# A change to a kernel

A Trainium2 kernel in Tile. Each change is traced through the code before it is run; then its result is given, and at the end why.

## The inputs

The reference program's inputs, by name, type and shape:

~~~text
L0_attn_u: float32 [2, 1024, 1024]
L0_attn_Lambda_ri: float32 [64, 2]
L0_attn_p_ri: float32 [64, 2]
L0_attn_q_ri: float32 [64, 2]
L0_attn_Vc_ri: float32 [64, 64, 2]
L0_attn_Ct_ri: float32 [1, 64, 2]
L0_attn_Bp: float32 [64, 1]
L0_attn_D: float32 [1]
L0_attn_log_step: float32 [1]
L0_ffn_gate_qweight: int32 [128, 2752]
L0_ffn_gate_scales: float32 [8, 2752]
L0_ffn_gate_qzeros: int32 [8, 344]
L0_ffn_gate_g_idx: int32 [1024]
L0_ffn_up_qweight: int32 [128, 2752]
L0_ffn_up_scales: float32 [8, 2752]
L0_ffn_up_qzeros: int32 [8, 344]
L0_ffn_up_g_idx: int32 [1024]
L0_ffn_down_qweight: int32 [344, 1024]
L0_ffn_down_scales: float32 [21, 1024]
L0_ffn_down_qzeros: int32 [21, 128]
L0_ffn_down_g_idx: int32 [2752]
~~~

## The kernel

This version passes the check below. Parts that the changes do not touch are left out, as marked.

~~~python
import math
from contextlib import ExitStack
import concourse.bass as bass
import concourse.tile as tile
from concourse import mybir
from concourse.masks import make_identity
from concourse._compat import with_exitstack
F32 = mybir.dt.float32
BF16 = mybir.dt.bfloat16
F16 = mybir.dt.float16
I32 = mybir.dt.int32
I8 = mybir.dt.int8
U8 = mybir.dt.uint8
U16 = mybir.dt.uint16
F32R = mybir.dt.float32r
AF = mybir.ActivationFunctionType
ALU = mybir.AluOpType
AX = mybir.AxisListType
ET = mybir.EngineType
PSUM = bass.MemoryType.PSUM
DRAM = bass.MemoryType.DRAM
P = 128
HID = 1024
INTER = 2752
TOK = 2048
TB = 512
NT = TB // P
NC = HID // P
NF = (INTER + P - 1) // P
GK = 8
GD = 21
TW = 6
WIDE = INTER // P
HALF = INTER - WIDE * P
WAVES = [list(range(3 * w, 3 * w + 3)) for w in range(5)] + [[15, 16], [17, 18], [19, 20]]
STEPS = [(w, g) for w in range(len(WAVES)) for g in range(GK)]
NH = HID // 512
EIGHT = 8.0
LIFT = 2.0**20
NST = 64
EPS = 1e-5
# ... lines 42 to 44 left out
ROUND = 12582912.0
def width(f):
    return min(P, INTER - f * P)
# ... lines 48 to 79 left out
):
# ... lines 81 to 83 left out
    const = ctx.enter_context(tc.tile_pool(name="const", bufs=1))
    small = ctx.enter_context(tc.tile_pool(name="small", bufs=2))
    xpool = ctx.enter_context(tc.tile_pool(name="x", bufs=10))
    xtpool = ctx.enter_context(tc.tile_pool(name="xT", bufs=1))
    hpool = ctx.enter_context(tc.tile_pool(name="h", bufs=2 * NF))
    wpool = ctx.enter_context(tc.tile_pool(name="w", bufs=5))
    bpool = ctx.enter_context(tc.tile_pool(name="bytes", bufs=6))
    qpool = ctx.enter_context(tc.tile_pool(name="q", bufs=4))
    gpool = ctx.enter_context(tc.tile_pool(name="g", bufs=3))
    hfpool = ctx.enter_context(tc.tile_pool(name="hf", bufs=3))
    ypool = ctx.enter_context(tc.tile_pool(name="y", bufs=4))
    ppool = ctx.enter_context(tc.tile_pool(name="ps", bufs=1, space=PSUM))
    dpool = ctx.enter_context(tc.tile_pool(name="dram", bufs=1, space=DRAM))
    turn_of = list(range(8))
    held = {}
    def bank(name, hold=False):
        i = next(i for i in turn_of if i not in held.values())
        turn_of.remove(i)
        turn_of.append(i)
        tile_ = ppool.tile([P, 512], F32, tag=f"bank{i}", name=name)
        if hold:
            held[id(tile_)] = i
        return tile_
    def acc(name):
        return bank(name, hold=True)
    def give_back(*tiles):
        for tile_ in tiles:
            i = held.pop(id(tile_))
            turn_of.remove(i)
            turn_of.append(i)
    def t4(name):
        return xpool.tile([P, HID], F32, tag="x", name=name)
    def t2(name, dt=F32):
        return hpool.tile([P, 512], dt, tag="h", name=name)
    ident = const.tile([P, P], F32, tag="ident", name="ident")
    make_identity(nc, ident)
    row_t = const.tile([P, 1], F32, tag="row", name="row_t")
    shift_t = const.tile([P, 1], I32, tag="shift", name="shift_t")
    def in_order_of_writing(f, *engines):
# ... lines 123 to 125 left out
        for e in engines:
            last = next((i for i in reversed(written[:start]) if i.engine == e), None)
            for ins in written[start:]:
                if ins.engine == e:
                    if last is not None:
                        tc.add_manual_dep(
# ... lines 132 to 140 left out
    x = {}
    ln = {}
    def load_x(b, src):
        x[b] = []
        for t in range(NT):
            xt = t4(f"x_{b}_{t}")
            nc.sync.dma_start(xt, src[t])
            x[b].append(xt)
    def rows_of(dram, b):
        return [dram[bass.ds(b * TB + t * P, P), :] for t in range(NT)]
    def moments(b, k):
        for _ in moments_by_tile(b, k):
            pass
    def moments_by_tile(b, k):
        name = f"{b}_{k}"
        stats = small.tile([P, NT, 2, 6], F32, tag="stats", name=f"stats_{name}")
        mv = small.tile([P, NT, 2], F32, tag="mv", name=f"mv_{name}")
        for t in range(NT):
            for i in range(2):
                nc.vector.bn_stats(stats[:, t, i, :], x[b][t][:, bass.ts(i, 512)])
            nc.vector.bn_aggr(mv[:, t, :], stats[:, t, :, :].rearrange("p a s -> p (a s)"))
            yield
        guess(b, k, mv)
    def guess(b, k, mv):
        name = f"{b}_{k}"
        ve = small.tile([P, NT], F32, tag="ve", name=f"ve_{name}")
        nc.vector.tensor_scalar(ve, mv[:, :, 1], EPS, None, ALU.add)
        r = small.tile([P, NT], F32, tag="r", name=f"r_{name}")
        half = small.tile([P, NT], I32, tag="half", name=f"half_{name}")
        nc.vector.tensor_scalar(half, ve.bitcast(I32), 1, None, ALU.logical_shift_right)
        nc.vector.tensor_scalar(
            r.bitcast(I32), half, -1.0, float(0x5F3759DF), ALU.mult, ALU.add
        )
        ln[b] = (mv, ve, r)
    def deviations(b, k, factor=1.0):
        mv, ve, r = ln.pop(b)
        e = small.tile([P, NT], F32, tag="e", name=f"e_{b}_{k}")
        for three in (3.0, 12.0, 768.0):
            nc.vector.tensor_tensor(e, r, r, ALU.mult)
            nc.vector.tensor_tensor(e, e, ve, ALU.mult)
            nc.vector.scalar_tensor_tensor(r, e, three, r, ALU.subtract, ALU.mult)
        nc.vector.tensor_scalar(r, r, -factor / 8192, None, ALU.mult)
        for t in range(NT):
            ln[b, t] = (mv[:, t, 0:1], r[:, t : t + 1], k)
        return r
    def normalized(b, t):
        m, r, k = ln[b, t]
        n = t4(f"xn_{b}_{k}_{t}")
        nc.vector.tensor_scalar(n, x[b][t], m, r, ALU.subtract, ALU.mult)
        return n
    def turned(n, name):
        ps = bank(name)
        for k in range(4):
            nc.tensor.transpose(ps[:, bass.ts(k, P)], n[:, bass.ts(k, P)], ident)
        return ps.rearrange("p (c t) -> p c t", c=4)
    pieces = {}
    def turn(b, t, n, half, by_pool=False):
        k = ln[b, t][2]
        if b not in pieces:
            pieces[b] = [
                xtpool.tile([P, NC, TB], dt, tag=f"xT{w}", name=f"xT{w}_{b}_{k}")
                for w, dt in (("h", F32R), ("l", F16))
            ]
        hi, lo = (a[:, 4 * half : 4 * half + 4, bass.ts(t, P)] for a in pieces[b])
        ps = turned(n, f"pt_{b}_{k}_{t}_{half}")
        if by_pool:
            both = gpool.tile([P, TB], F32, tag="g", name=f"turn_{b}_{k}_{t}_{half}")
            both = both.rearrange("p (c t) -> p c t", c=4)
            nc.scalar.copy(both, ps)
            nc.gpsimd.tensor_copy(hi, both)
            nc.gpsimd.tensor_tensor(lo, both, hi.bitcast(F32), ALU.subtract)
        else:
            nc.scalar.copy(hi, ps)
            nc.vector.tensor_tensor(lo, ps, hi.bitcast(F32), ALU.subtract)
    UNITS = 2 * WIDE + 1
    rat = const.tile([P, UNITS, GK], F32, tag="rat", name="rat")
    ratd = const.tile([P, NC, GD], F32, tag="ratd", name="ratd")
    s_gu = const.tile([P, UNITS, GK], F32, tag="s_gu", name="s_gu")
    s_dn = const.tile([P, NC, GD], F32, tag="s_dn", name="s_dn")
    z_dram = dpool.tile([2 * GK, INTER], I32, tag="z", name="z_dram")
    zd_dram = dpool.tile([GD, HID], I32, tag="zd", name="zd_dram")
    ok = const.tile([P, 8], F32, tag="ok", name="ok")
    flag = const.tile([1, 1], I32, tag="flag", name="flag")
    SEG = 8
    SEGD = 4
    def zero_words(which):
        if which:
            n = HID // 8 // SEGD
            z = t2("zq_1").bitcast(I32)[: GD * SEGD, :n]
            nc.sync.dma_start(z, down_qz.rearrange("g (s n) -> (g s) n", s=SEGD))
            return z
        n = INTER // 8 // SEG
        z = t2("zq_0").bitcast(I32)[:, :n]
        for i, src in enumerate((gate_qz, up_qz)):
            own = slice(GK * SEG * i, GK * SEG * (i + 1))
            nc.scalar.dma_start(z[own], src.rearrange("g (s n) -> (g s) n", s=SEG))
        return z
    def unpacked_zeros(tab, z, zi):
        p, n = z.shape
        for k in range(8):
            nc.vector.tensor_scalar(
                zi.rearrange("p (a k) -> p k a", k=8)[:, k, :],
                z,
                4 * k,
                15,
                ALU.logical_shift_right,
                ALU.bitwise_and,
            )
        nc.vector.tensor_scalar(
            tab.bitcast(U16).rearrange("p (n k) -> p n k", k=2),
            zi.unsqueeze(2).to_broadcast([p, 8 * n, 2]),
            -8.0 * 257,
            120.0 * 257,
            ALU.mult,
            ALU.add,
        )
    def zero_points(which, z):
        p, n = z.shape
        zi, tab = (t2(f"{a}_{which}").bitcast(I32)[:p, : 8 * n] for a in ("zi", "ztab"))
        unpacked_zeros(tab, z, zi)
        dst, seg = (zd_dram, SEGD) if which else (z_dram, SEG)
        nc.sync.dma_start(dst.rearrange("g (s n) -> (g s) n", s=seg), tab)
    def inverse(inv, s, name):
        sq = t2(f"sq_{name}")[:, : s.shape[1]]
        nc.vector.tensor_tensor(sq, s, s, ALU.mult)
        nc.vector.scalar_tensor_tensor(inv, sq, 2.0**-60, s, ALU.is_lt, ALU.add)
        nc.vector.reciprocal(inv, inv)
    def scale_rows(k0, k1, queue=nc.sync):
        n = k1 - k0
        row = t4(f"srow_{k0}") if n > 4 else t2(f"srow_{k0}")
        for m, src in enumerate((gate_s, up_s)):
            queue.dma_start(row[m * GK : (m + 1) * GK, : n * P], src[:, k0 * P : k1 * P])
        if k1 < WIDE:
            return row, None
        half = t2("srow_half")
        for m, src in enumerate((gate_s, up_s)):
            queue.dma_start(half[:GK, m * HALF : (m + 1) * HALF], src[:, WIDE * P :])
        return row, half
    def scales(k0, k1, rows):
        n = k1 - k0
        row, half = rows
        ps = bank(f"ps_s{k0}")
        u0, u1 = 2 * k0, 2 * k1
# ... lines 284 to 287 left out
        if k1 == WIDE:
            nc.tensor.transpose(ps[:, bass.ts(2 * n, GK)], half[:GK, :P], ident[:GK, :GK])
            u1 = UNITS
        s = s_gu[:, u0:u1]
# ... lines 292 to 294 left out
        inverse(inv, flat(s), k0)
        own = rat[:, u0:u1]
        inv = inv.rearrange("p (u g) -> p u g", g=GK)
        nc.vector.tensor_tensor(own[:, :, : GK - 1], s[:, :, : GK - 1], inv[:, :, 1:], ALU.mult)
        nc.vector.tensor_scalar(
            own[:, :, GK - 1 :], s[:, :, GK - 1 :], 1.0 / (EIGHT * LIFT), None, ALU.mult
        )
    def scales_down():
        ps = bank("ps_d")
        for i in range(2):
            row = t2(f"drow_{i}")
            nc.sync.dma_start(row[:GD], down_s[:, bass.ts(i, 512)])
            for k in range(4):
                nc.tensor.transpose(
                    ps[:, bass.ts(4 * i + k, GD)], row[:GD, bass.ts(k, P)], ident[:GD, :GD]
                )
        n = NC * GD
        flat = s_dn.rearrange("p c g -> p (c g)")
        nc.vector.tensor_copy(flat, ps[:, :n])
        inv = t2("inv_d")[:, :n]
        inverse(inv, flat, "d")
        inv = inv.rearrange("p (c g) -> p c g", c=NC)
        nc.vector.tensor_tensor(
            ratd[:, :, : GD - 1], s_dn[:, :, : GD - 1], inv[:, :, 1:], ALU.mult
# ... lines 319 to 322 left out
    def in_range(s, col):
        n = s.shape[1]
        sq = t2(f"rs_{col}")[:, :n]
        nc.vector.tensor_tensor(sq, s, s, ALU.mult)
        for k, (op, lim) in enumerate(((ALU.is_ge, 2.0**-60), (ALU.is_le, 2.0**60))):
            t = t2(f"rg_{col}_{k}")[:, :n]
            nc.vector.tensor_scalar(t, sq, lim, None, op)
            nc.vector.tensor_reduce(ok[:, col + k : col + k + 1], t, AX.X, ALU.min)
    def in_order():
        nc.gpsimd.memset(ok, 1.0)
        in_range(s_gu.rearrange("p u g -> p (u g)"), 0)
        in_range(s_dn.rearrange("p c g -> p (c g)"), 2)
        ix = t4("ix")
        for dst, src, o in ((row_t, c_row, HID - 2), (shift_t.bitcast(F32), c_shift.bitcast(F32), HID - 1)):
            nc.sync.dma_start(ix[:, o : o + 1], src)
            nc.gpsimd.tensor_copy(dst, ix[:, o : o + 1])
# ... lines 339 to 344 left out
        nc.sync.dma_start(raw[full : full + 1, 2, : INTER - full * P], down_idx[full * P :].unsqueeze(0))
        f = t4("ixf")[:32, : 3 * P].rearrange("p (i k) -> p i k", i=3)
        nc.vector.tensor_copy(f, raw)
        nc.vector.tensor_scalar(f, f, float(GD - 1), None, ALU.min)
        want = small.tile([32, 1], F32, tag="want", name="want")
# ... lines 350 to 355 left out
        all_ok = small.tile([P, 1], F32, tag="all_ok", name="all_ok")
        nc.vector.tensor_reduce(all_ok, ok[:, 0:6], AX.X, ALU.min)
        ps = bank("ps_ok")
        nc.tensor.matmul(ps[:1, :1], all_ok, ok[:, 6:7], start=True, stop=True)
        nc.vector.tensor_scalar(flag, ps[:1, :1], P - 0.5, None, ALU.is_lt)
    def units(w):
        got = [2 * f + i for i in range(2) for f in WAVES[w]]
        return got + [2 * WIDE] * (w == len(WAVES) - 1)
    width_of = lambda w: len(units(w)) * P
    w_q = [
        dpool.tile([HID, width_of(w)], I8, tag=f"wq{w}", name=f"wq{w}") for w in range(len(WAVES))
    ]
    wd_q = [dpool.tile([INTER, 512], I8, tag=f"wdq{a}", name=f"wdq{a}") for a in range(NH)]
    def columns(w):
        f0, f1 = WAVES[w][0], WAVES[w][-1] + 1
        got = [(i, f0 * P, f1 * P) for i in range(2)]
        if w == len(WAVES) - 1:
            got += [(i, WIDE * P, INTER) for i in range(2)]
        o = 0
        for i, lo, hi in got:
            yield slice(o, o + hi - lo), i, lo, hi
            o += hi - lo
    first_tile = bpool.tile([P, width_of(0)], I8, tag="b", name="b_0_0")
    minus_128 = const.tile([P, 1], F32, tag="minus_128", name="minus_128")
    packed = {}
    NIBBLES = 0x78787878
    def fetch(w, queues=(nc.sync, nc.sync)):
        raw = t4(f"raw_{w}").bitcast(I32)[:, : width_of(w)]
        for own, i, lo, hi in columns(w):
            queues[i].dma_start(raw[:, own], (gate_qw, up_qw)[i][:, lo:hi])
        packed[w] = [raw, None]
    def fetch_zeros(w):
        z = t4(f"z_{w}").bitcast(I32)[:, : width_of(w)]
        for own, i, lo, hi in columns(w):
            src = z_dram[GK * i : GK * i + GK, lo:hi]
            nc.sync.dma_start(z[:, own], src.unsqueeze(1).to_broadcast([GK, 16, hi - lo]))
        packed[w][1] = z
    def first_zero_words():
        n = width_of(0) // 8
        z = t2("zq_first").bitcast(I32)[:, :n]
        for queue, (own, i, lo, hi) in zip((nc.sync, nc.scalar), columns(0)):
            own = slice(own.start // 8, own.stop // 8)
            src = (gate_qz, up_qz)[i][:, lo // 8 : hi // 8]
            wide = src.unsqueeze(1).to_broadcast([GK, 16, own.stop - own.start])
            queue.dma_start(z[:, own], wide)
        return z
    def first_split(zq):
        n = width_of(0)
        z, zi, even = (t4(f"{a}_w0").bitcast(I32)[:, :n] for a in ("z", "zi", "even"))
        raw = packed.pop(0)[0]
        unpacked_zeros(z, zq, zi)
# ... lines 407 to 411 left out
        nc.vector.tensor_scalar(both, both, 0x8080, None, ALU.bitwise_xor)
        def rest():
            upper = even.bitcast(U16).rearrange("p (n k) -> p n k", k=2)[:, :, 1]
            nc.vector.tensor_scalar(upper, upper, 0x8080, None, ALU.bitwise_xor)
        def dequantize(j):
            q = t2(f"q_0_{j}").bitcast(I8)[:, :n]
            view = lambda a, dt: a.bitcast(dt).rearrange("p (n k) -> p k n", k=4)[:, j // 2, :]
            if j in (0, 2):
                nc.scalar.activation(q, view(even, U8), AF.Identity, bias=minus_128)
            else:
                nc.gpsimd.tensor_copy(q, view(raw if j % 2 else even, I8))
            nc.sync.dma_start(first_tile[j:P:8], q[: P // 8])
            queue = nc.sync if j in (0, 2) else nc.gpsimd
            queue.dma_start(w_q[0].rearrange("(r j) n -> j r n", j=8)[j], q)
        return rest, dequantize
    def signed_bytes(key, raw, even, z):
        view = lambda a: a.bitcast(I8).rearrange("p (n k) -> p k n", k=4)
        packed[key] = view(even), view(raw)
        shifts = (3, ALU.logical_shift_left), (1, ALU.logical_shift_right)
        for part, (n, shift) in zip((even, raw), shifts):
            both = part.bitcast(U16)
            nc.vector.tensor_scalar(part, raw, n, NIBBLES, shift, ALU.bitwise_and)
            yield
            nc.vector.tensor_tensor(both, both, z.bitcast(U16), ALU.add)
            yield
            nc.vector.tensor_scalar(both, both, 0x8080, None, ALU.bitwise_xor)
            yield
    def split(w):
        raw, z = packed[w]
        even = t4(f"even_{w}").bitcast(I32)[:, : width_of(w)]
        return signed_bytes(w, raw, even, z)
    def in_pieces(at, hooks_and_steps, pieces):
        held = {}
        def piece(last):
            def step():
                if not held:
                    held[0] = pieces()
                for _ in held[0]:
                    if not last:
                        break
            in_order_of_writing(step, ET.DVE)
# ... lines 453 to 455 left out
    def dequantize(w, j):
        q = qpool.tile([P, width_of(w)], I8, tag="q", name=f"q_{w}_{j}")
        nc.gpsimd.tensor_copy(q, packed[w][j % 2][:, j // 2, :])
        nc.sync.dma_start(w_q[w].rearrange("(r j) n -> j r n", j=8)[j], q)
        if j == 7:
            packed.pop(w)
    def fetch_down(a, rt):
        n = min(P, INTER // 8 - rt * P)
        cs = bass.ts(a, 512)
        both = t4(f"rawd_{a}_{rt}").bitcast(I32)[:n].rearrange("p (i n) -> p i n", i=2)
        nc.sync.dma_start(both[:, 0], down_qw[rt * P : rt * P + n, cs])
        z = t4(f"zd_{a}_{rt}").bitcast(I32)[:n, :512]
        g0 = 8 * rt
        full = min(8, GD - g0)
        src = zd_dram[g0 : g0 + full, cs]
        nc.sync.dma_start(z[: 16 * full], src.unsqueeze(1).to_broadcast([full, 16, 512]))
        if n > 16 * full:
            rest = n - 16 * full
            nc.sync.dma_start(z[16 * full :], zd_dram[GD - 1 : GD, cs].to_broadcast([rest, 512]))
        packed[a, rt] = (both, z)
    def split_down(a, rt):
        both, z = packed[a, rt]
        return signed_bytes((a, rt), both[:, 0], both[:, 1], z)
    def dequantize_down(a, rt, j):
        src = packed[a, rt][j % 2][:, j // 2, :]
        n = src.shape[0]
        q = qpool.tile([P, 512], I8, tag="q", name=f"qd_{a}_{rt}_{j}")[:n]
        nc.gpsimd.tensor_copy(q, src)
        rows = wd_q[a][8 * P * rt : 8 * P * rt + 8 * n]
        nc.sync.dma_start(rows.rearrange("(r j) n -> j r n", j=8)[j], q)
        if j == 7:
            packed.pop((a, rt))
    def first_weights(up, dn, at):
        for w in range(1, len(WAVES)):
            s0 = (0, 3, 8 * w - 15)[min(w, 3) - 1]
            steps = (0, 1, 2, 2, 3, 3) if w == 1 else range(6)
            in_pieces(at, [(up, s0 + d) for d in steps], lambda w=w: split(w))
            copies = {1: (2, 2, 3, 3, 3, 3, 3, 3), 2: (3, 3, 4, 4, 6, 6, 7, 7)}
# ... lines 494 to 498 left out
        s0 = len(STEPS) - 12
        when = lambda n: (up, s0 + n) if n < 12 else (dn, (5 * (n - 12)) // 6)
        for n in range(6 * 8):
            k, j = divmod(n, 8)
# ... lines 503 to 508 left out
    LOAD, MAKE = 4, 3
    queue = []
    for j in range(TOK // TB * 2):
        queue += [(j, "up", s) for s in range(len(STEPS))]
        queue += [(j, "down", d) for d in range(NH * NF)]
    loaded, made = {}, {}
    def load_bytes(i):
# ... lines 516 to 519 left out
        if stage == "up":
            w, g = STEPS[s]
            loaded[i] = t = bpool.tile([P, width_of(w)], I8, tag="b", name=f"b_{j}_{s}")
# ... lines 523 to 525 left out
        loaded[i] = t = bpool.tile([P, 512], I8, tag="b", name=f"bd_{j}_{s}")
# ... lines 527 to 529 left out
    def make_weights(i):
        j, stage, s = queue[i]
        b = loaded.pop(i)
        made[i] = t = wpool.tile(list(b.shape), F32R, tag="w", name=f"w_{stage}_{j}_{s}")
        if j == 0 and stage == "up" and s > 2 and s % GK in (1, 2, 5):
            nc.scalar.copy(t, b)
        else:
            nc.gpsimd.tensor_copy(t, b)
    at_use = [0]
    def next_weights():
        i = at_use[0]
        at_use[0] += 1
        for k in range(LOAD) if i == 0 else ():
            load_bytes(k)
        for k in range(MAKE) if i == 0 else ():
            make_weights(k)
        if i + LOAD < len(queue):
            load_bytes(i + LOAD)
        if i + MAKE < len(queue):
            make_weights(i + MAKE)
        return made.pop(i)
    h = {}
    def scaled(on_act, dst, src, sc):
        if on_act:
            nc.scalar.activation(dst, src, AF.Copy, scale=sc)
        else:
            nc.vector.tensor_tensor(dst, src, sc.to_broadcast([P, TB]), ALU.mult)
    def gate_up(j, b, hooks):
        hi, lo = pieces[b]
        ps = {}
        for s, (wi, g) in enumerate(STEPS):
# ... lines 561 to 603 left out
    def gated(j, f, pg, pu):
        g = gpool.tile([P, TB], F32, tag="g", name=f"g_{j}_{f}")
        nc.scalar.activation(g, pg, AF.Silu, scale=rat[:, 2 * f, GK - 1 :])
        hf = hfpool.tile([P, TB], F32, tag="hf", name=f"hf_{j}_{f}")
        last = rat[:, 2 * f + 1, GK - 1 :]
        nc.vector.scalar_tensor_tensor(hf, pu, last, g, ALU.mult, ALU.mult)
        hi = hpool.tile([P, TB], F32R, tag="h", name=f"hh_{j}_{f}")
        nc.gpsimd.tensor_copy(hi, hf)
        lo = hpool.tile([P, TB], F32R, tag="h", name=f"hl_{j}_{f}")
        nc.gpsimd.tensor_tensor(lo, hf, hi.bitcast(F32), ALU.subtract)
        h[f] = (hi, lo)
    def gated_half(j, p):
        last = rat[:, 2 * WIDE, GK - 1 :]
        low, high = slice(0, HALF), slice(HALF, P)
        g = gpool.tile([P, TB], F32, tag="g", name=f"g_{j}_half")
        nc.scalar.activation(g[high], p[low], AF.Silu, scale=last[low])
        hf = hfpool.tile([P, TB], F32, tag="hf", name=f"hf_{j}_half")
        nc.vector.scalar_tensor_tensor(hf[high], p[high], last[high], g[high], ALU.mult, ALU.mult)
        both = hpool.tile([P, TB], F32R, tag="h", name=f"hb_{j}")
        nc.vector.tensor_copy(both[high], hf[high])
        nc.vector.tensor_tensor(both[low], hf[high], both[high].bitcast(F32), ALU.subtract)
        h[WIDE] = (both,)
    yT = {}
    def down(j, b, hooks):
        steps = [(a, f) for a in range(NH) for f in range(NF)]
        for d, (a, f) in enumerate(steps):
# ... lines 630 to 634 left out
            for c in range(4):
# ... lines 636 to 647 left out
                elif f == NF - 1:
                    y = ypool.tile([P, TB], F32, tag="y", name=f"y_{j}_{a}_{c}")
# ... lines 650 to 653 left out
    def back(b, a, t):
        ps = bank(f"pb_{b}_{a}_{t}")
        for c in range(4):
            nc.tensor.transpose(ps[:, bass.ts(c, P)], yT[a, c][:, bass.ts(t, P)], ident)
        part = x[b][t][:, bass.ts(a, 512)]
        nc.vector.tensor_tensor(part, part, ps, ALU.add)
    near = const.tile([P, 4, P], F32, tag="near", name="near")
    after = const.tile([P, 4, P], F32, tag="after", name="after")
    ahead = const.tile([P, 4, P], F32, tag="ahead", name="ahead")
    middle = const.tile([P, 2, P], F32, tag="middle", name="middle")
    k_dram = dpool.tile([1, P - 1 + HID], F32, tag="k", name="k_dram")
    s4 = {}
    def s4_poles():
        vc = t4("s4_vc").rearrange("p (c m) -> p c m", c=8)
        free = vc[:, 4:8, :].rearrange("p c m -> p (c m)")
        used = [0]
        def tiny(n=1, dt=F32):
            used[0] += n
            return free[:, used[0] - n : used[0]].bitcast(dt)
# ... lines 673 to 714 left out
        halves = [slice(0, 512), slice(512, HID)]
        for own in halves:
# ... lines 717 to 722 left out
        for own in halves:
# ... lines 724 to 733 left out
        for own in halves:
# ... lines 735 to 771 left out
        def tiny(n):
            used[0] += n
            return work[:, used[0] - n : used[0]]
        half = tiny(2 * NC).rearrange("p (i c) -> p i c", i=2)
# ... lines 776 to 789 left out
        sums = tiny(8 * NC).rearrange("p (c k) -> p c k", k=8)
# ... lines 791 to 794 left out
        def op(o, l, r, f):
            if o not in tmp:
                tmp[o] = tiny(NC)
            nc.gpsimd.tensor_tensor(tmp[o], l, r, f)
            return tmp[o]
        mul, add, sub = ALU.mult, ALU.add, ALU.subtract
# ... lines 801 to 837 left out
        rest = t2("s4_rest")
# ... lines 839 to 863 left out
    def s4_toeplitz():
# ... lines 865 to 891 left out
        for dst, d in ((after, 3), (ahead, 1)):
            yield
            own = dst[:, 0:3]
            nc.gpsimd.tensor_tensor(own, blocks[:, d : d + 5 : 2], blocks[:, 2:7:2], ALU.subtract)
            yield
            nc.gpsimd.tensor_tensor(dst[:, 3], dst[:, 2], dst[:, 1], ALU.subtract)
            nc.gpsimd.tensor_tensor(dst[:, 2], dst[:, 0], dst[:, 1], ALU.subtract)
        for i in range(2):
            src = blocks[:, 2 + 4 * i]
            nc.gpsimd.tensor_tensor(middle[:, i], src, blocks[:, 4], ALU.subtract)
    def s4_tables():
        yield from s4_poles()
        yield
        yield from s4_roots()
        yield
        yield from s4_response()
        yield
        yield from s4_toeplitz()
    S4_PIECES = 63
    def convolve(b, t, s, name):
        sums = ypool.tile([P, TB], F32, tag="y", name=f"sums_{name}")
        sums = sums.rearrange("p (c t) -> p c t", c=4)
        quad = ypool.tile([P, TB], F32, tag="y", name=f"quad_{name}")
        quad = quad[:, : 2 * P].rearrange("p (c t) -> p c t", c=2)
        nc.gpsimd.tensor_tensor(sums[:, 0:3], s[:, 0:6:2, :], s[:, 1:6:2, :], ALU.add)
        nc.gpsimd.tensor_tensor(quad, s[:, 0:2, :], s[:, 2:4, :], ALU.add)
        nc.gpsimd.tensor_tensor(sums[:, 3], sums[:, 0], sums[:, 1], ALU.add)
        def product(dst, lhsT, rhs, start=False, stop=False):
            nc.tensor.matmul(dst, lhsT, rhs, start=start, stop=stop, skip_group_check=True)
        for o in range(2):
            if o:
                yield
            own = bank(f"pc_{name}_{o}")
            flat = own.rearrange("p (d m) -> p d m", d=4)
            mine = s[:, 4 * o : 4 * o + 4]
            product(flat[:, 0:2], mine[:, 0], near[:, 0:2], start=True)
            product(flat[:, 1], mine[:, 1], near[:, 0])
            product(flat[:, 2:4], mine[:, 2], near[:, 0:2])
            product(flat[:, 3], mine[:, 3], near[:, 0])
            product(flat[:, 3], mine[:, 0], after[:, 0])
            product(flat[:, 2], mine[:, 1], ahead[:, 0], stop=(o == 0))
            both = bank(f"pb_{name}_{o}")
            if o == 0:
                product(both[:, :P], sums[:, 0], near[:, 2], start=True, stop=True)
            else:
                for y in range(2):
                    product(flat[:, 2 * y + 1], s[:, 2 - 2 * y], after[:, 2 + y])
                    product(flat[:, 2 * y], s[:, 3 - 2 * y], ahead[:, 2 + y], stop=(y == 1))
                twice = both.rearrange("p (y m) -> p y m", y=4)
                product(twice[:, 0], sums[:, 1], middle[:, 0], start=True)
                product(twice[:, 1], sums[:, 0], middle[:, 1])
                product(twice[:, 1], sums[:, 2], near[:, 2])
                for y in range(2):
                    product(twice[:, y], sums[:, 3], near[:, 3])
                product(twice[:, 3], quad[:, 0], after[:, 1])
                product(twice[:, 2], quad[:, 1], ahead[:, 1], stop=True)
            part = x[b][t][:, bass.ts(o, 512)]
            nc.vector.tensor_tensor(part, part, own, ALU.add)
            part = part.rearrange("p (y h m) -> p y h m", y=2, h=2)
            if o == 0:
                part = part[:, 1]
                add = both[:, :P].unsqueeze(1).to_broadcast([P, 2, P])
                nc.vector.tensor_tensor(part, part, add, ALU.add)
            else:
                add = twice[:, 0:2].unsqueeze(2).to_broadcast([P, 2, 2, P])
                nc.vector.tensor_tensor(part, part, add, ALU.add)
                add = twice[:, 2:4].unsqueeze(1).to_broadcast([P, 2, 2, P])
                nc.vector.tensor_tensor(part, part, add, ALU.add)
    def turn_whole(n, name):
        s = t4(name).rearrange("p (c t) -> p c t", c=NC)
        for half in range(2):
            ps = turned(n[:, bass.ts(half, 512)], f"{name}_{half}")
            dst = s[:, 4 * half : 4 * half + 4, :]
            if half:
                nc.vector.tensor_copy(dst, ps)
            else:
                nc.scalar.copy(dst, ps)
        return s
    def general():
        w_f = [
            dpool.tile([P, 2, NC, width(f)], F32, tag=f"wf{f}", name=f"wf{f}") for f in range(NF)
        ]
        wd_f = [dpool.tile([width(f), HID], F32, tag=f"wdf{f}", name=f"wdf{f}") for f in range(NF)]
        def one_hot(dst, idx_dram, n, groups, packed, name):
            raw = t4(f"ix_{name}")
            i = raw[:, :n].bitcast(I32)
            nc.sync.dma_start(i, idx_dram.partition_broadcast(P))
            f = t4(f"if_{name}")[:, :n]
            nc.vector.tensor_copy(f, i)
            neg = raw[:, :n]
# ... lines 982 to 984 left out
            if packed:
                f = f.rearrange("p (r j) -> p j r", j=NC)
                dst = dst.rearrange("p (j r) -> p j r", j=NC)
            nc.vector.tensor_scalar(dst, f, row_t, None, ALU.is_equal)
        def gather_table(dst, s_dram, z_dram, groups, n, name):
            s = t4(f"s_{name}")[:, :n]
            nc.gpsimd.memset(s, 0.0)
            for k in range(3):
# ... lines 993 to 1003 left out
            for k in range(1, 3):
                for lo in range(k, 3):
                    rows = slice(32 * lo, 32 * lo + 32)
                    nc.vector.tensor_tensor(s[rows, :], s[rows, :], dst[rows, :], ALU.subtract)
                    nc.vector.tensor_copy(dst[rows, :], s[rows, :])
        def table(s_dram, z_dram, groups, n, name):
            tab = t2(f"tab_{name}").bitcast(BF16)
            gather_table(tab[:, :n], s_dram, z_dram, groups, n, name)
            return tab
        def weights(part, lhsT_of, rhs_of, n, parts, name):
            view = lambda ps: ps[: part.shape[0], : n * parts]
            for what, rows, op in (("z", slice(96, P), ALU.subtract), ("s", slice(0, 96), ALU.mult)):
                ps = bank(f"p{what}_{name}")
                for k in range(parts):
                    lhsT = lhsT_of(k)[rows]
                    nc.tensor.matmul(
                        ps[: lhsT.shape[1], k * n : (k + 1) * n],
                        lhsT,
                        rhs_of(k)[rows],
                        start=True,
                        stop=True,
                    )
                src = part.bitcast(I32) if what == "z" else part
                nc.vector.tensor_tensor(part, src, view(ps), op)
        oh = []
        for i, ix in enumerate((gate_idx, up_idx)):
            o = t2(f"oh_{i}").bitcast(BF16)
            one_hot(o, ix, HID, GK, True, f"{i}")
            oh.append(o)
        for f in range(NF):
            m = width(f)
# ... lines 1035 to 1042 left out
            for i, src in enumerate((gate_qw, up_qw)):
                qw = t2(f"qw_{f}_{i}").bitcast(I32)[:, :m]
                nc.sync.dma_start(qw, src[:, f * P : f * P + m])
                for a in range(2):
# ... lines 1047 to 1066 left out
                    )
        table_d = table(down_s, down_qz, GD, HID, "d")
        ohd = []
        for c0 in range(0, INTER, HID):
            n = min(HID, INTER - c0)
            o = t2(f"ohd_{c0}").bitcast(BF16)
            one_hot(o[:, :n], down_idx[c0 : c0 + n], n, GD, False, f"d{c0}")
            ohd.append(o)
        for f in range(NF):
            m = width(f)
            wd = t4(f"wd1_{f}")
            wi = wd.bitcast(I32)[:m]
            for k in range(8):
# ... lines 1080 to 1083 left out
            for nh in range(2):
                weights(
                    wd[:m, bass.ts(nh, 512)],
                    lambda k: ohd[f // NC][:, bass.ts(f % NC, P)][:, :m],
                    lambda k: table_d[:, bass.ts(nh, 512)],
                    512,
# ... lines 1090 to 1093 left out
        def packed_rows(n, t, xt, name):
            for half in range(2):
                ps = bank(f"{name}_{t}_{half}")
                for k in range(4):
                    src = n.rearrange("p (r j) -> p j r", j=NC)[:, 4 * half + k, :]
                    nc.tensor.transpose(ps[:, bass.ts(k, P)], src, ident)
                for k in range(4):
                    nc.vector.tensor_copy(xt[4 * half + k][:, bass.ts(t, P)], ps[:, bass.ts(k, P)])
        def feed_forward(b, k):
            moments(b, k)
            deviations(b, k)
            xt = [t2(f"xt_{b}_{k}_{c}") for c in range(NC)]
            for t in range(NT):
                packed_rows(normalized(b, t), t, xt, f"pp_{b}_{k}")
            hs = []
            for f in range(NF):
                m = width(f)
                got = []
                for i in range(2):
                    ps = bank(f"pf_{b}_{k}_{f}_{i}")
                    for a in range(2):
# ... lines 1115 to 1117 left out
                        for j in range(4):
                            c = 4 * a + j
                            nc.tensor.matmul(
                                ps[:m], w[:, j, :], xt[c], start=(c == 0), stop=(c == NC - 1)
                            )
                    got.append(ps)
                g = gpool.tile([P, TB], F32, tag="g", name=f"gf_{b}_{k}_{f}")
                nc.scalar.activation(g[:m], got[0][:m], AF.Silu)
                hf = t2(f"hf_{b}_{k}_{f}")
                nc.vector.tensor_tensor(hf[:m], g[:m], got[1][:m], ALU.mult)
                hs.append(hf)
            for t0 in range(0, NT, 2):
                ps = {(t, nh): bank(f"pd_{b}_{k}_{t}_{nh}") for t in (t0, t0 + 1) for nh in range(2)}
                for f in range(NF):
                    m = width(f)
                    wd = t4(f"wdl_{b}_{k}_{t0}_{f}")
                    nc.sync.dma_start(wd[:m], wd_f[f])
                    for (t, nh), p in ps.items():
# ... lines 1136 to 1145 left out
        for _ in s4_tables():
            pass
        for b in range(TOK // TB):
            load_x(b, rows_of(u, b))
            feed_forward(b, 1)
            moments(b, 2)
            deviations(b, 2)
            for t in range(NT):
                s = turn_whole(normalized(b, t), f"gt_{b}_{t}")
                for _ in convolve(b, t, s, f"g{b}_{t}"):
# ... lines 1156 to 1160 left out
    x_dram = [dpool.tile([P, HID], F32, tag=f"xs{t}", name=f"xs{t}") for t in range(TOK // P)]
    saved = lambda b: x_dram[b * NT : (b + 1) * NT]
    JOBS = [(0, 1), (1, 1), (0, 3), (1, 3), (2, 1), (3, 1), (2, 3), (3, 3)]
    def fast():
        for j, (b, k) in enumerate(JOBS):
            prev = JOBS[j - 1] if j else None
            after = JOBS[j + 1] if j + 1 < len(JOBS) else None
            up, dn = {}, {}
            def at(hooks, s, f):
                hooks.setdefault(s, []).append(f)
            if prev:
                pb, pk = prev
                for t in range(NT):
                    at(up, t, lambda t=t: back(pb, 1, t))
                if pk == 1:
                    late = 34 if j == 1 else 0
                    at(up, 4, lambda: moments(pb, 2))
                    at(up, 5, lambda: deviations(pb, 2))
                    s4x, s4n = {}, {}
                    def norm(t):
                        s4n[t] = normalized(pb, t)
                    def swap(t):
                        s4x[t] = turn_whole(s4n.pop(t), f"st_{pb}_{t}")
                    parts = {}
                    def conv(t):
                        parts[t] = convolve(pb, t, s4x.pop(t), f"{pb}_{t}")
                        next(parts[t])
                    for t in range(NT):
                        at(up, late + 8 + 4 * t, lambda t=t: norm(t))
                        at(up, late + 10 + 4 * t, lambda t=t: swap(t))
                        at(up, late + 12 + 4 * t, lambda t=t: conv(t))
                        at(up, late + 13 + 4 * t, lambda t=t: next(parts[t], None))
                    at(up, late + 27, lambda: moments(pb, 3))
                    at(up, late + 28, lambda: deviations(pb, 3, LIFT))
                    def save():
                        for t, dst in enumerate(saved(pb)):
                            nc.sync.dma_start(dst, x[pb][t])
                    at(up, late + 28, save)
                else:
                    def store():
                        for t, dst in enumerate(rows_of(out, pb)):
                            nc.sync.dma_start(dst, x[pb][t])
                        x.pop(pb)
                    at(up, 4, store)
            if j == 0:
                rows = {3: srow_next}
                for first_use, s, k0, k1 in ((5, 0, 3, 9), (14, 6, 9, 15), (30, 11, 15, WIDE)):
                    if k0 > 3:
                        load = lambda k0=k0, k1=k1: rows.update({k0: scale_rows(k0, k1)})
                        at(up, s, lambda load=load: in_order_of_writing(load, ET.SP))
                    at(up, first_use, lambda k0=k0, k1=k1: scales(k0, k1, rows.pop(k0)))
                at(up, 40, scales_down)
                zeros = lambda: zero_points(1, zeros_down)
                at(up, 12, lambda: in_order_of_writing(zeros, ET.DVE, ET.SP))
                for c in range(2, NC):
                    more = lambda c=c: rows_by_chunk(c)
                    at(up, c - 2, lambda more=more: in_order_of_writing(more, *STARTING))
                first_weights(up, dn, at)
            if j == 1:
                tables = s4_tables()
                for i in range(S4_PIECES):
                    piece = lambda: in_order_of_writing(lambda: next(tables, None), ET.DVE)
                    at(up, 1 + 42 * i // S4_PIECES, piece)
            if j == 2:
                at(up, 30, in_order)
            if after:
                ab, ak = after
                if ak == 1:
                    at(up, 55 if j == 0 else 6, lambda: load_x(ab, rows_of(u, ab)))
                    if j == 0:
                        steps = [(dn, d) for d in range(3, 8)]
                        in_pieces(at, steps, lambda: moments_by_tile(ab, 1))
                        newton = lambda: deviations(ab, 1, LIFT)
                        at(dn, 8, lambda: in_order_of_writing(newton, ET.DVE))
                    else:
                        both = lambda: moments(ab, 1)
                        at(up, 44, lambda: in_order_of_writing(both, ET.DVE))
                        at(up, 45, lambda: deviations(ab, 1, LIFT))
                an = {}
                pool = j == 0
                def anorm(t):
                    an[t] = normalized(ab, t)
                o = 9 if j == 0 else 0
                for t in range(NT):
                    at(dn, o + 1 + 4 * t, lambda t=t: anorm(t))
                    at(dn, o + 2 + 4 * t, lambda t=t: turn(ab, t, an[t][:, :512], 0, by_pool=pool))
                    at(dn, o + 4 + 4 * t, lambda t=t: turn(ab, t, an[t][:, 512:], 1, by_pool=pool))
            o, gap = (27, 3) if j == 0 else (21, 4)
            at(dn, o, lambda: load_x(b, rows_of(u, b) if k == 1 else saved(b)))
            for t in range(NT):
                at(dn, o + 5 + gap * t, lambda t=t: back(b, 0, t))
            gate_up(j, b, up)
            down(j, b, dn)
        b = JOBS[-1][0]
        for t, dst in enumerate(rows_of(out, b)):
            back(b, 1, t)
            nc.sync.dma_start(dst, x[b][t])
    STARTING = ET.Activation, ET.DVE, ET.SP
    first = {}
    def first_moments(between):
        stats = small.tile([P, NT, 2, 6], F32, tag="stats", name="stats_0_1")
        mv = small.tile([P, NT, 2], F32, tag="mv", name="mv_0_1")
        scratch = t4("scratch")
        squares = small.tile([P, 2], F32, tag="squares", name="squares")
        for i, t in enumerate((1, 3)):
            mean = mv[:, t, 0:1]
            nc.scalar.activation(scratch, x[0][t], AF.Copy, scale=1.0 / HID, accum_out=mean)
            nc.scalar.activation(
                scratch, x[0][t], AF.Square, bias=mean, scale=-1.0, accum_out=squares[:, i : i + 1]
            )
        for t in (0, 2):
            for i in range(2):
                nc.vector.bn_stats(stats[:, t, i, :], x[0][t][:, bass.ts(i, 512)])
            nc.vector.bn_aggr(mv[:, t, :], stats[:, t, :, :].rearrange("p a s -> p (a s)"))
            between[t]()
        nc.vector.tensor_scalar(mv[:, 1:4:2, 1], squares, 1.0 / HID, None, ALU.mult)
        guess(0, 1, mv)
        return mv, scratch
    def first_rows(t, lo, hi):
        half = lo // 512
        if lo % 512 == 0:
            first[t, half] = t2(f"xn_0_1_{t}_{half}")
        n = first[t, half][:, lo - 512 * half : hi - 512 * half]
        m, r, _ = ln[0, t]
        src = first["x"][t][:, lo:hi]
        if t % 2 or half:
            nc.scalar.activation(n, src, AF.Identity, bias=first["bias"][:, t : t + 1], scale=r)
        else:
            nc.vector.tensor_scalar(n, src, m, r, ALU.subtract, ALU.mult)
    def first_turn(c):
        if c == 0:
            pieces[0] = [
                xtpool.tile([P, NC, TB], dt, tag=f"xT{w}", name=f"xT{w}_0_1")
                for w, dt in (("h", F32R), ("l", F16))
            ]
        hi, lo = (a[:, c, :] for a in pieces[0])
        ps = bank(f"pt_0_1_{c}")
        for t in range(NT):
            src = first[t, c // 4][:, bass.ts(c % 4, P)]
            nc.tensor.transpose(ps[:, bass.ts(t, P)], src, ident)
        if c < 5:
            nc.scalar.copy(hi, ps)
            nc.vector.tensor_tensor(lo, ps, hi.bitcast(F32), ALU.subtract)
        else:
            both = gpool.tile([P, TB], F32, tag="g", name=f"turn_0_1_{c}")
            nc.scalar.copy(both, ps)
            nc.gpsimd.tensor_copy(hi, both)
            nc.gpsimd.tensor_tensor(lo, both, hi.bitcast(F32), ALU.subtract)
    def rows_by_chunk(c):
        if c < 4:
            first_rows(2 * c - 4, 512, HID)
        first_turn(c)
    def keep_warm(n, src=None):
        ps = bank("warm")
        for k in range(n):
            nc.tensor.transpose(ps[:, :P], ident if src is None else src[:, :P], ident)
    def start():
        zq = first_zero_words()
        first["x"] = x[0] = [t4(f"x_0_{t}") for t in range(NT)]
        fetch(0, (nc.sync, nc.scalar))
        for t, src in enumerate(rows_of(u, 0)):
            (nc.sync, nc.scalar)[t % 2].dma_start(x[0][t], src)
        nc.gpsimd.memset(minus_128, -128.0)
        warm = small.tile([P, 1], F32, tag="warm", name="warm")
# ... lines 1325 to 1327 left out
        zeros_down = zero_words(1)
        rest, dequantize_first = first_split(zq)
        for j in (1, 3, 5, 7):
            dequantize_first(j)
        mv, scratch = first_moments({0: rest, 2: lambda: None})
        for j in (4, 6, 0, 2):
            dequantize_first(j)
# ... lines 1335 to 1337 left out
        bias = small.tile([P, NT], F32, tag="bias", name="bias")
        r = deviations(0, 1, LIFT)
        nc.vector.scalar_tensor_tensor(bias, mv[:, :, 0], -1.0, r, ALU.mult, ALU.mult)
        first["bias"] = bias
        for t in range(NT):
            first_rows(t, 0, P)
        zero_points(0, zeros)
# ... lines 1345 to 1352 left out
        for t in (1, 3):
            first_rows(t, 512, HID)
        fetch_zeros(1)
        fetch(2)
# ... lines 1357 to 1365 left out
_INS = [
# ... lines 1367 to 1388 left out
_OUTS = [((2, 1024, 1024), "float32")]
def _constants():
    import numpy as _np
    L = HID
    k = _np.arange(L)
    a = _np.pi * k / L
    rows = _np.stack([_np.sin(a), _np.cos(a)])
    half = _np.stack([_np.cos(a), _np.sin(a)]).reshape(2, NC, P).transpose(2, 0, 1)
    turn = 2 * _np.pi * ((_np.arange(P)[:, None] * k[None, :]) % L) / L
    dft = _np.stack([_np.cos(turn), _np.sin(turn)], axis=1)
# ... lines 1399 to 1404 left out
    return {
        "c_rows": f(rows),
        "c_half": f(half),
        "c_dft": f(dft),
        "c_eight": f(eight),
# ... lines 1410 to 1412 left out
def kernel(**inputs):
# ... lines 1414 to 1422 left out
    for name, a in given.items():
        arrays[f"in_{name}_dram"] = a
        args.append(
            nc.dram_tensor(
                f"in_{name}_dram", a.shape, _mybir.dt.from_np(a.dtype), kind="ExternalInput"
            ).ap()
        )
    for i, (shape, dtype) in enumerate(_OUTS):
        dt = _mybir.dt.from_np(_np.dtype(dtype))
        args.append(nc.dram_tensor(f"out_{i}_dram", shape, dt, kind="ExternalOutput").ap())
    with _tile.TileContext(nc) as tc:
# ... lines 1434 to 1438 left out
~~~

## The check

Each version is built for the chip and then run in the instruction-level simulator with its race detector on. The run must end, and the outputs must be finite and agree with the reference within bounds. A version can fail by a data race, a semaphore race, a deadlock, NaN or inf, wrong values, a read of memory that it has not written, or a refusal by the build. The simulator fills memory that was never written with NaN and refuses most reads of bytes that still belong to an earlier tile. Tile gives a tile its slot at its first write; tiles of one tag take their slots in the order in which the code first writes them, while other ready work may be reordered; a deadlock over slots is found when the kernel is built.

## Change 1, to the kernel above

~~~diff
--- before.py
+++ after.py
@@ -212,6 +212,46 @@
         else:
             nc.scalar.copy(hi, ps)
             nc.vector.tensor_tensor(lo, ps, hi.bitcast(F32), ALU.subtract)
+    def turn_by_dma(b, t, after):
+        k = ln[b, t][2]
+        name = f"{b}_{k}_{t}"
+        if b not in pieces:
+            pieces[b] = [
+                xtpool.tile([P, NC, TB], dt, tag=f"xT{w}", name=f"xT{w}_{b}_{k}")
+                for w, dt in (("h", F32R), ("l", F16))
+            ]
+        hi_t, lo_t = (a[:, :, bass.ts(t, P)] for a in pieces[b])
+        halves = [slice(0, 512), slice(512, HID)]
+        m, r, _ = ln[b, t]
+        n = t4(f"xn_{name}")
+        for own in halves:
+            nc.vector.tensor_scalar(n[:, own], x[b][t][:, own], m, r, ALU.subtract, ALU.mult)
+        yield
+        hi = t4(f"hi_{name}").bitcast(F32R)
+        top = hfpool.tile([P, HID], BF16, tag="hf", name=f"top_{name}")
+        mid = hfpool.tile([P, HID], BF16, tag="hf", name=f"mid_{name}")
+        lo = gpool.tile([P, HID], F16, tag="g", name=f"lo_{name}")
+        for own in halves:
+            nc.gpsimd.tensor_copy(hi[:, own], n[:, own])
+            nc.gpsimd.tensor_copy(top[:, own], n[:, own])
+            yield
+            nc.gpsimd.tensor_tensor(mid[:, own], hi[:, own].bitcast(F32), top[:, own], ALU.subtract)
+            yield
+            nc.gpsimd.tensor_tensor(lo[:, own], n[:, own], hi[:, own].bitcast(F32), ALU.subtract)
+            yield
+        both = t4(f"turned_{name}").bitcast(BF16).rearrange("p (i c t) -> p i c t", i=2, c=NC)
+        def transposes():
+            nc.sync.dma_start(both[:, 0], top, transpose=True)
+            nc.sync.dma_start(both[:, 1], mid, transpose=True)
+            nc.sync.dma_start(lo_t, lo, transpose=True)
+        yield
+        transposes()
+        def sums():
+            for half in range(2):
+                own = slice(4 * half, 4 * half + 4)
+                nc.gpsimd.tensor_tensor(hi_t[:, own], both[:, 0, own], both[:, 1, own], ALU.add)
+                yield
+        after.append(sums())
     UNITS = 2 * WIDE + 1
     rat = const.tile([P, UNITS, GK], F32, tag="rat", name="rat")
     ratd = const.tile([P, NC, GD], F32, tag="ratd", name="ratd")
@@ -1241,7 +1281,17 @@
                 def anorm(t):
                     an[t] = normalized(ab, t)
                 o = 9 if j == 0 else 0
-                for t in range(NT):
+                turns = {}
+                def turning(t):
+                    if t not in turns:
+                        turns[t] = [], []
+                        turns[t] += (turn_by_dma(ab, t, turns[t][1]),)
+                    rest = turns[t][1] or turns[t][2:]
+                    next(rest[0], None)
+                for t in range(NT if j else 0):
+                    for d in (0, 1, 2, 3, 4, 5, 6, 8, 10, 11):
+                        at(dn, 1 + 9 * t + d, lambda t=t: turning(t))
+                for t in range(0 if j else NT):
                     at(dn, o + 1 + 4 * t, lambda t=t: anorm(t))
                     at(dn, o + 2 + 4 * t, lambda t=t: turn(ab, t, an[t][:, :512], 0, by_pool=pool))
                     at(dn, o + 4 + 4 * t, lambda t=t: turn(ab, t, an[t][:, 512:], 1, by_pool=pool))
~~~

### Trace

1. The diff has two hunks.
   - Hunk 1 adds the generator `turn_by_dma`. It touches tag `x` (`n`, `hi`, `both`), tag `hf` (`top`, `mid`), tag `g` (`lo`) and the two `xT` tiles of `pieces[b]`. It adds VectorE, GpSimd and SP DMA work, and no PSUM bank or manual semaphore.
   - Hunk 2 adds `turns` and `turning`, hooks ten calls per t into `dn` for j of 1 and above, and keeps the old `turn` path for j == 0 only.

2. Sizes and operands of hunk 1.
   - `top` and `mid` are [128, 1024] BF16, 2048 bytes a partition, equal to the [128, 512] F32 tiles already in `hf`. `lo` in F16 is also 2048 bytes in `g`. `both` is one 4096-byte `x` tile seen as 2048 BF16, so `p (i c t)` with i=2, c=8 gives t=128. No slot grows.
   - The GpSimd operands are all in SBUF, so its lack of PSUM access is not met.

3. Are the DMA transposes legal?
   - The Trainium skill's DMA page asks for HWDGE, an SBUF destination, a 2-byte dtype, partitions in multiples of 16 and 32-byte alignment.
   - `nc.sync` is HWDGE. The sources are BF16, BF16 and F16 with 128 partitions. `lo_t` starts at 128·t·2 = 256·t bytes within its row, and `both[:, 1]` starts at 2048 bytes.
   - The page's warning about two transposing streams concerns different queues, and all three starts here are on SP. The stated limits are met. The skill does not say how a three-dimensional destination is accepted, so some doubt stays.

4. Does the arithmetic keep the value? `hi` is n rounded to F32R, `top` is n in BF16, `mid` is hi − top in BF16, and `lo` is n − hi in F16. The sum `both[:, 0] + both[:, 1]` written as F32R is meant to rebuild hi. Nothing in the printed lines makes that grossly wrong. This rests on enough bits in `mid`, and stays a small precision question.

5. Slots of `x`, ten of them, in the down stage of j=1 (ab=0).
   - x[0] holds 4. The hooks for t run from dn 1+9t to dn 12+9t: 1..12, 10..21, 19..30 and 28..39. There are NH·NF = 2·22 = 44 steps, so all of them lie inside the stage.
   - At dn 10 `n_1` comes and at dn 11 `hi_1`, while `n_0` and `hi_0` had their last reader at dn 7. `both_1` is first written at the transposes of dn 20.
   - At dn 21 `load_x(b)` needs four slots. x[0][0..2] are done by then because n_0, n_1 and n_2 have been computed (dn 1, 10, 19), and the `turning` hooks are registered before the load. Live there are x[0][3], both_1, n_2, hi_2 and four new tiles, about 8 of 10.
   - No instruction that frees a slot sits behind a later SP start. No slot cycle appears.

6. Slots of `hf` (3) and `g` (3). At dn 11 the t=0 transposes are traced before `top_1`, since t=0's hook was appended first. `mid_1` at dn 12 then takes the slot of `top_0` after the transpose. `gated`, the printed user of `hf`, belongs to the up stage. These queues drain.

7. Now the count of `next` calls, which decides what is really issued. For t=0 the d values are 0, 1, 2, 3, 4, 5, 6, 8, 10, 11: ten calls. `turns[t]` begins as `([], [])`, and `+=` makes it `([], [], generator)`. While `turns[t][1]` is empty, `turns[t][2:]` gives the generator.
   - Call 1 (d=0): both halves of `n`, then `yield`.
   - Call 2 (d=1): hi and top of half 0. Call 3 (d=2): mid of half 0. Call 4 (d=3): lo of half 0.
   - Calls 5, 6 and 7 (d=4, 5, 6): the same for half 1, the last stopping at the `yield` after lo.
   - Call 8 (d=8): `both` is created, then `yield`.
   - Call 9 (d=10): `transposes()`, then `after.append(sums())`, and the generator ends. The default `None` absorbs the end.
   - Call 10 (d=11): `turns[t][1]` holds `sums()`. The first `next` issues half 0, `hi_t[:, 0:4]`, and stops at its `yield`.

8. `sums()` loops `for half in range(2)` and needs a second `next` to issue half 1, `own = slice(4, 8)`. Is there an eleventh call? The tuple of d has ten members and `turning` is named nowhere else in the diff. t=1 (last call at dn 21), t=2 (dn 30) and t=3 (dn 39) have the same ten. So `hi_t[:, 4:8]` is written for no t.

9. Does anything else write chunks 4 to 7 of `xTh` for this job?
   - The old `turn` wrote both halves with half 0 and half 1, but its loop is now `range(0 if j else NT)`, empty for j of 1 and above. `first_turn` serves only block 0 in job 0.
   - `lo_t` covers all eight chunks through its whole-row transpose, so only the hi tile lacks data.

10. Who reads them? `gate_up` takes `hi, lo = pieces[b]` and runs over `STEPS`, with g in range(GK), GK = 8 = NC. Its matmul lines are left out, but `first_turn` fills every c from 0 to 7 and a contraction over HID = 1024 needs all eight chunks.
   - Job 1 still has pieces made by the old path at j=0. The first use of the new ones is job 2, (0, 3).
   - The `xTh` tile for `0_3` is a new tile in the single slot of its tag (`bufs=1`), first written by half 0 of `sums`. Its columns for chunks 4..7 hold bytes of the tile for `1_1`.
   - The place where `pieces` is popped is left out. The name with `_{k}` and the test `if b not in pieces` point to a new tile per job.

11. Ordering of what is issued: `sums` half 0 reads `both` after the SP transposes, and Tile adds those waits. The later `n` for another t reads a different x[ab][t]. No race shows.

12. Weighing: the missing second `next` on `sums()` is certain on every schedule, and the read follows at step g=4 of job 2's first wave. Nothing at build was seen to refuse it, with the three-dimensional transpose destination the remaining doubt. The forecast is a run that stops at a read of bytes the new hi tile never wrote, still belonging to the earlier tile. Wrong values come second, and a refusal over the transposes third.

Verdict before the run: it reads memory that it has not written, or goes out of bounds (chance of passing: 4 in 100).

### Result

The version read memory that it had not written, or went out of bounds.

~~~text
RuntimeError: Attempt to read data for sbuf tensor xTh_0_3_5243 (id: 825) accessed memory that's potentially conflicting with
  - xTh_1_1_2568 (line 201, id: 454)
~~~

## Trying a fix

Steps 8 to 10 of the trace found this fault: `xTh_0_3` is the tile whose `hi_t[:, 4:8]` is never written, and `xTh_1_1` its predecessor in the single slot. A repair can supply the eleventh call; `d` of 12 leaves every earlier issue in place.

~~~diff
--- before.py
+++ after.py
@@ -1290,5 +1290,5 @@
                     next(rest[0], None)
                 for t in range(NT if j else 0):
-                    for d in (0, 1, 2, 3, 4, 5, 6, 8, 10, 11):
+                    for d in (0, 1, 2, 3, 4, 5, 6, 8, 10, 11, 12):
                         at(dn, 1 + 9 * t + d, lambda t=t: turning(t))
                 for t in range(0 if j else NT):
~~~

The eleventh call resumes `sums()` and writes chunks 4 to 7 for each t. The last falls at dn 40 of 44 steps. `both_1` now lives until dn 22, past the load at dn 21: with x[ab][3], `n_2`, `hi_2` and four loads that makes 8 of 10 slots. The transposes were already built and issued as they stand. What remains is whether their layout and the BF16 pair keep the values within bounds. Chance of passing: 85 in 100.

The patched version passed the check.

The run confirms that an eleventh call per t completes `hi_t`, and that the transpose layout and the BF16 pair stay within the check's bounds; the patched version was not run on a chip. The patch cures the fault. It keeps the whole change, and half 1 of `sums()` comes one hook after half 0. The same list of d serves all four t, so no other place needs mending.

## Why change 1 failed

The deciding rule comes from the code: a generator advances one `yield` per `next`, so a fixed list of hooks must also count the calls that a second, appended generator needs. Before the change, `turn` was hooked with half 0 and half 1 for each t, and that wrote all eight chunks. The check's rule on bytes of an earlier tile only reports the gap. A chip would use the old bytes as chunks 4 to 7 of the hi operand and give wrong values (not run).

The trace in hindsight. Steps 7 to 9 decided it: ten calls, eleven needed, and no other writer of `hi_t[:, 4:8]`. Step 6 is false in "`gated`, the printed user of `hf`": `gated_half` also takes a tile from `hfpool`. Its words that `gated` "belongs to the up stage" rest on left-out lines of `gate_up`, as does the reader and its moment in steps 10 and 12. The message settles the doubt in step 10 over `pieces`: a new tile was made. The patched version keeps the transposes and the three-part split, so the conclusions of steps 3 and 4 hold in the check.

To carry over. When work is split into a generator driven by a fixed list of hooks, count the `next` calls against the yields, including those of a second generator it appends, and see that the last piece is reached.
